# A change to a kernel

A Trainium2 kernel in raw Bass. Each change is traced through the code before it is run; then its result is given, and at the end why.

## The inputs

From the reference program:

~~~python
kernel_name = 'mk_decoder_postln_d2_seqx_r4_55ddc0'
~~~

The reference program's inputs, by name, type and shape:

~~~text
x: float32 [2, 1024, 256]
ctx_1024: float32 [2, 64, 256]
fside_BxSxS2_0: float32 [2, 1024, 64]
L0_attn_w_in: float32 [768, 256]
L0_attn_b_in: float32 [768]
L0_attn_conv_w: float32 [768, 3]
L0_attn_conv_b: float32 [768]
L0_attn_w1: float32 [64, 33]
L0_attn_b1: float32 [64]
L0_attn_w2: float32 [512, 64]
L0_attn_b2: float32 [512]
L0_attn_filt_bias: float32 [2, 256]
L0_attn_filt_decay: float32 [2, 256]
L0_attn_w_out: float32 [256, 256]
L0_attn_b_out: float32 [256]
L0_xattn_Wq: float32 [256, 256]
L0_xattn_bq: float32 [256]
L0_xattn_Wk: float32 [256, 256]
L0_xattn_bk: float32 [256]
L0_ffn_slot_init: float32 [64, 256]
L0_ffn_w1: float32 [512, 128]
L0_ffn_b1: float32 [128]
L0_ffn_w2: float32 [128, 64]
L0_ffn_b2: float32 [64]
L0_ffn_tau: float32 [1]
L0_ffn_Wih: float32 [768, 256]
L0_ffn_Whh: float32 [768, 256]
L0_ffn_bih: float32 [768]
L0_ffn_bhh: float32 [768]
L0_ffn_wq: float32 [256, 64]
L0_ffn_bq: float32 [64]
L0_ffn_wk: float32 [256, 64]
L0_ffn_bk: float32 [64]
L0_ffn_wv: float32 [256, 256]
L0_ffn_bv: float32 [256]
L0_ffn_ln_g: float32 [256]
L0_ffn_ln_b: float32 [256]
L0_ffn_wvp: float32 [256, 256]
L0_ffn_bvp: float32 [256]
L0_ffn_wo: float32 [256, 256]
L0_ffn_bo: float32 [256]
L1_attn_in_proj_w: float32 [768, 256]
L1_attn_in_proj_b: float32 [768]
L1_attn_out_proj_w: float32 [256, 256]
L1_attn_out_proj_b: float32 [256]
L1_xattn_Wq: float32 [256, 256]
L1_xattn_bq: float32 [256]
L1_xattn_Wk: float32 [256, 256]
L1_xattn_bk: float32 [256]
L1_xattn_Wv: float32 [256, 256]
L1_xattn_bv: float32 [256]
L1_xattn_beta_risk: float32 []
L1_xattn_beta_prio: float32 []
L1_xattn_beta_impl: float32 []
L1_ffn_gate_weight: float32 [32, 256]
L1_ffn_e_score_correction_bias: float32 [32]
L1_ffn_experts_gate_up: float32 [32, 256, 256]
L1_ffn_experts_down: float32 [32, 256, 128]
L1_ffn_shared_gate_w: float32 [256, 256]
L1_ffn_shared_up_w: float32 [256, 256]
L1_ffn_shared_down_w: float32 [256, 256]
~~~

## The kernel

This version passes the check below. Parts that the changes do not touch are left out, as marked.

~~~python
from contextlib import ExitStack
import math
import numpy as np
import concourse.bass as bass
from concourse import mybir
F32 = mybir.dt.float32
F32R = mybir.dt.float32r
ALU = mybir.AluOpType
ACT = mybir.ActivationFunctionType
AX = mybir.AxisListType
B, L, D = 2, 1024, 256
TOK = B * L
P = 128
TILES = TOK // P
UNITS = TILES // 2
GROUPS = TILES // 4
KD = D // P
BANK = 512
BLOCKS = L // P
CLASSES = BLOCKS
KEYS = 64
SLOTS, TOP_SLOTS = 64, 8
# ... lines 23 to 26 left out
EMB = 33
FREQ = 10.0
# ... lines 29 to 35 left out
NCOLS = _at
class Record:
    pass
class Steps:
    def __init__(self, eng, sem):
        self.eng, self.sem, self.n = eng, sem, 0
    def mark(self, ins):
        ins.then_inc(self.sem, 1)
        self.n += 1
        return self.n
    def wait(self, value=None):
        self.eng.wait_ge(self.sem, self.n if value is None else value)
    def chain(self, ins):
        self.mark(ins)
        self.wait()
def new_semaphore(nc, m, name):
    m.semaphores.append(nc.alloc_semaphore(name))
    return m.semaphores[-1]
# ... lines 54 to 57 left out
def col(m, name, j=0, rows=P):
    at = COLS[name][0] + j
    return m.cols[0:rows, at:at + 1]
def rows_of(vector, n=P):
    return vector.rearrange("(o n) -> o n", o=1).to_broadcast([n, vector.shape[0]])
def chunks(matrix):
    return matrix.rearrange("(k p) n -> p k n", p=P)
def norm_state(nc, m, scope, tag):
# ... lines 66 to 69 left out
    s.rstd = scope.enter_context(nc.sbuf_tensor(f"{tag}_rstd", [P, UNITS, 2], F32))
    s.shift = scope.enter_context(nc.sbuf_tensor(f"{tag}_shift", [P, UNITS, 2], F32))
    s.out_done, s.summed, s.stats, s.root, s.scaled, s.normed, s.turned, s.xt_done = (
        new_semaphore(nc, m, f"{tag}_{n}") for n in
        ("out_done", "summed", "stats", "root", "scaled", "normed", "turned", "xt_done"))
    return s
def norm_sum(v, dve, m, s, u, bank, first=lambda: None):
# ... lines 77 to 87 left out
def norm_root(a, m, s, u):
    a.wait_ge(s.stats, 2 * u + 2)
    a.activation(s.std[:, u, :], s.mv[:, u, :, 1], ACT.Sqrt, bias=m.eps[:, 0:1]).then_inc(s.root, 1)
def norm_scale(v, dve, s, u):
    v.wait_ge(s.root, u + 1)
    dve.chain(v.reciprocal(s.rstd[:, u, :], s.std[:, u, :]))
    v.scalar_tensor_tensor(s.shift[:, u, :], s.mv[:, u, :, 0], -1.0, s.rstd[:, u, :],
                           ALU.mult, ALU.mult).then_inc(s.scaled, 1)
def norm_apply(a, m, s, u):
    a.wait_ge(s.scaled, u + 1)
    for i in range(2):
        x = m.X[:, 2 * u + i, :]
        a.activation(x, x, ACT.Identity, bias=s.shift[:, u, i:i + 1],
                     scale=s.rstd[:, u, i:i + 1]).then_inc(s.normed, 1)
def norm_turn(t, m, s, u, banks):
# ... lines 103 to 105 left out
    out = m.PS[:, banks[u % 2], :].rearrange("p (k i t) -> p k i t", k=KD, i=2)
    for k in range(KD):
        for i in range(2):
            ins = t.transpose(out[:, k, i, :], m.X[:, 2 * u + i, k * P:(k + 1) * P], m.ident[:, :])
    ins.then_inc(s.turned, 1)
def norm_copy(a, m, s, u, banks):
# ... lines 112 to 138 stand in the diff
                pool.memset(padded[:, :, :, L + 1:L + 2], 0.0).then_inc(pads, 1)
                pool.memset(m.eps[:, :], EPS).then_inc(eps_set, 1)
                pool.memset(m.ones[:, :], 1.0).then_inc(eps_set, 1)
            @block.tensor
            def _(t):
                def project(c):
                    for g in range(GROUPS):
                        n = GROUPS * c + g
                        if c == 0:
                            t.wait_ge(xt_loaded[g], 16)
                        if n >= 4:
                            t.wait_ge(biased, n - 3)
                        for k in range(KD):
                            ins = t.matmul(m.PS[:, n % 4, :], W[:, k, c * P:(c + 1) * P],
                                           m.XT[:, k, g * BANK:(g + 1) * BANK], start=k == 0, stop=k == KD - 1)
                        ins.then_inc(product, 1)
                def turn(c):
                    t.wait_ge(tapped, 2 * c + 2)
                    for j in range(4):
# ... lines 158 to 178 stand in the diff
                            a.wait_ge(tapped, 2 * c - 2)
# ... lines 180 to 185 stand in the diff
                    a.activation(taps[:, c % 2, :, :], padded[:, c % 2, :, 1:L + 1], ACT.Identity,
# ... lines 187 to 192 stand in the diff
                        if n:
                            v.wait_ge(tapped, 2 * c + 1)
                        v.scalar_tensor_tensor(taps[:, c % 2, :, :], padded[:, c % 2, :, j:j + L],
                                               col(m, "conv_w", 3 * c + j), taps[:, c % 2, :, :],
                                               ALU.mult, ALU.add).then_inc(tapped, 1)
                def place(c):
                    for j in range(4):
                        v.wait_ge(turned, 4 * c + j + 1)
# ... lines 201 to 283 stand in the diff
    UPDATES = (4, 6, 2, 0, 1, 3, 5, 7)
    remade = lambda o, a: BLOCKS * (o - 1) + UPDATES.index(a) + 1
# ... lines 286 to 292 stand in the diff
        OD = [SUMS[:, 7 + i, :] for i in range(4)]
        G = [SUMS[:, i, :] for i in range(8)]
        ODD = sb("odd", [P, 2, BANK])
# ... lines 296 to 302 stand in the diff
            "spectra", "kept", "products", "joined", "inverses", "held", "sums", "combined", "added", "updated"))
# ... lines 304 to 313 stand in the diff
                    plus, minus = (1, 2) if sign > 0 else (2, 1)
                    t.matmul(m.PS[:, bank, :], M[:, c, 0, :], re, start=True, stop=False)
                    t.matmul(m.PS[:, bank, :], M[:, c, minus, :], im, start=False, stop=True)
                    t.matmul(m.PS[:, bank + 1, :], M[:, c, 0, :], im, start=True, stop=False)
                    return t.matmul(m.PS[:, bank + 1, :], M[:, c, plus, :], re, start=False, stop=True)
                def forward(n):
                    t.wait_ge(halves, 4 * (n + 1))
                    for i, c in enumerate(classes(n)):
                        if 0 < n <= PAIRS:
# ... lines 323 to 336 stand in the diff
                    for s in range(PAIRS + 1):
                        if s < PAIRS:
                            forward(PAIRS * (o + 1) + s)
                        if s >= 1:
                            inverse(PAIRS * o + s - 1)
            @block.scalar
            def _(a):
                def scale_evens(tr):
                    v = source(tr)
                    if tr == 1:
                        a.wait_ge(evened, 2 * PAIRS)
                    for dst, block_, factor in ((W4, 4, math.sqrt(0.5)), (S1, 6, sin(2, 0)), (C1, 6, cos(2, 0))):
                        if tr >= 2:
                            a.wait_ge(updated, remade(tr - 1, block_))
                        a.activation(dst, v(block_), ACT.Copy, scale=factor).then_inc(evens_scaled, 1)
# ... lines 352 to 390 left out
            def _(pool):
                own = Steps(pool, pstep)
                def start_evens(tr):
# ... lines 394 to 396 left out
                    own.mark(pool.tensor_tensor(PLUS, source(tr)(0), W4, ALU.add))
                    own.mark(pool.tensor_tensor(MINUS, source(tr)(0), W4, ALU.subtract))
                def even_sums(n):
                    if n % PAIRS == 0:
                        own.wait()
                    if n % PAIRS in (0, 2):
# ... lines 403 to 409 stand in the diff
                    pool.tensor_tensor(im, s, W4, ALU.add if j < 2 else ALU.subtract).then_inc(evened, 1)
                def join(r):
                    for i in range(2):
                        pool.wait_ge(products, 8 * r + 4 * i + 4)
                        pool.tensor_tensor(T[:, i, 0, :], T[:, i, 0, :], T[:, i, 1, :], ALU.subtract).then_inc(joined, 1)
                        pool.tensor_tensor(T[:, i, 2, :], T[:, i, 2, :], T[:, i, 3, :], ALU.add).then_inc(joined, 1)
# ... lines 416 to 424 left out
                for o in range(ORDERS):
                    start_evens(o + 1)
                    for s in range(PAIRS + 2):
                        if s < PAIRS:
                            even_sums(PAIRS * (o + 1) + s)
                        if 1 <= s <= PAIRS:
                            join(PAIRS * o + s - 1)
                        if s >= 2:
# ... lines 433 to 439 stand in the diff
                    if tr:
                        v.wait_ge(evened, 2 * PAIRS * tr)
                    v.scalar_tensor_tensor(C0, src, cos(2, 0), S1, ALU.mult, ALU.add).then_inc(mixed, 1)
                    v.scalar_tensor_tensor(S0, src, sin(2, 0), C1, ALU.mult, ALU.add).then_inc(mixed, 1)
                    v.wait_ge(mixed, 4 * tr + 2)
                    v.scalar_tensor_tensor(S1, src, cos(2, 0), S1, ALU.mult, ALU.subtract).then_inc(mixed, 1)
                    v.scalar_tensor_tensor(C1, src, sin(2, 0), C1, ALU.mult, ALU.subtract).then_inc(mixed, 1)
                def sum_odds(k):
                    tr, j = k // 2, k % 2
                    v.wait_ge(odds_scaled, 4 * (k + 1))
                    for dst, block_, factor in ((OD[0], 5, cos(5, j)), (OD[1], 7, cos(7, j)),
                                                (OD[2], 5, -sin(5, j)), (OD[3], 7, -sin(7, j))):
                        v.scalar_tensor_tensor(dst, source(tr)(block_), factor, dst, ALU.mult, ALU.add).then_inc(odd_summed, 1)
                    v.wait_ge(odd_summed, 4 * (k + 1))
                def split(n):
# ... lines 455 to 458 left out
                    for z in range(2):
                        if n % 2 == 0:
                            ins = v.tensor_tensor(ODD[:, z, :], OD[2 * z], OD[2 * z + 1], ALU.add)
                        else:
                            ins = v.tensor_tensor(ODD[:, z, :], OD[3 - 2 * z], OD[2 - 2 * z], ALU.subtract)
# ... lines 464 to 470 stand in the diff
                    v.tensor_tensor(two[:, 0, :], two[:, 0, :], ODD[:, 0, :], ALU.subtract).then_inc(halves, 1)
                    v.tensor_tensor(two[:, 1, :], ODD[:, 1, :], two[:, 1, :], ALU.add).then_inc(halves, 1)
                def multiply(r):
                    o = r // PAIRS
                    if r == 0:
                        v.wait_ge(kept, 4 * PAIRS)
                    for i, c in enumerate(classes(r)):
                        v.wait_ge(spectra, 2 * (PAIRS + r) + i + 1)
# ... lines 479 to 481 left out
                        for to, (vz, hz) in enumerate(((0, 0), (1, 1), (0, 1), (1, 0))):
                            v.tensor_tensor(T[:, i, to, :].rearrange("p (b n) -> p b n", b=B),
                                            m.PS[:, 2 * i + vz, :].rearrange("p (b n) -> p b n", b=B),
                                            h[hz], ALU.mult).then_inc(products, 1)
                def gather(k):
# ... lines 487 to 490 left out
                    one, two = ([Q[:, i, z, :] for z in range(4)] for i in range(2))
# ... lines 492 to 507 left out
                    for n, (a, g, factor) in enumerate(seconds):
                        v.wait_ge(added, 15 * k + n + 1)
                        v.scalar_tensor_tensor(Y[:, a, :], G[g], factor, Y[:, a, :], ALU.mult, ALU.add).then_inc(added, 1)
# ... lines 511 to 514 left out
                def update(o):
                    v.wait_ge(added, 30 * (o + 1))
                    for a in UPDATES:
                        v.tensor_tensor(m.V[:, 2, a, :], Y[:, a, :], m.V[:, o, a, :], ALU.mult).then_inc(updated, 1)
                    v.wait_ge(updated, BLOCKS * (o + 1))
# ... lines 520 to 522 left out
                for o in range(ORDERS):
                    at = PAIRS * (o + 1)
                    mix_evens(o + 1)
                    split(at)
                    split(at + 1)
                    multiply(at - PAIRS)
                    split(at + 2)
# ... lines 530 to 537 stand in the diff
    banks = (4, 5)
    with ExitStack() as scope:
        sem = lambda n: new_semaphore(nc, m, f"ho_{n}")
        W = scope.enter_context(nc.sbuf_tensor("ho_w", [P, KD, D], F32))
        bias = scope.enter_context(nc.sbuf_tensor("ho_bias", [P, D], F32))
        s = norm_state(nc, m, scope, "ho")
        loaded, step, biased, vturned, vcopied = (sem(n) for n in ("loaded", "step", "biased", "vturned", "vcopied"))
        xl = [sem(f"x{u}") for u in range(4)]
        x = d["x"].rearrange("(i p) d -> p i d", p=P)
        with nc.Block(no_gpsimd_drain=True) as block:
            @block.sync
            def _(sp):
                sp.dma_start(bias[:, :], rows_of(d["hy_b_out"])).then_inc(loaded, 16)
                sp.dma_start(W[:, :, :], chunks(d["hy_w_outT"])).then_inc(loaded, 16)
                for g in range(4):
                    sp.dma_start(m.X[:, 4 * g:4 * g + 4, :], x[:, 4 * g:4 * g + 4, :]).then_inc(xl[g], 16)
            @block.gpsimd
            def _(pool):
                pool.wait_ge(loaded, 32)
                for u in range(UNITS):
                    pool.wait_ge(xl[u // 2], 16)
                    xu = m.X[:, 2 * u:2 * u + 2, :]
                    pool.tensor_tensor(xu, xu, bias[:, :].unsqueeze(1).to_broadcast([P, 2, D]), ALU.add).then_inc(biased, 1)
            @block.tensor
            def _(t):
                def turn(u):
# ... lines 564 to 566 left out
                    for k in range(KD):
                        for i in range(2):
                            at = b * D + k * P
# ... lines 570 to 605 left out
            def _(v):
                dve = Steps(v, step)
                for u in range(UNITS + 1):
                    if u < UNITS:
                        v.wait_ge(biased, u + 1)
                        norm_sum(v, dve, m, s, u, u % 4)
                    if u >= 1:
                        norm_scale(v, dve, s, u - 1)
def cross_attend(nc, d, m, layer):
    BK = B * KEYS
# ... lines 616 to 618 left out
    with ExitStack() as scope:
        sem = lambda n: new_semaphore(nc, m, f"{tag}_{n}")
        sb = lambda n, shape: scope.enter_context(nc.sbuf_tensor(f"{tag}_{n}", shape, F32))
        WkT, Wq, ctxT = sb("wkT", [P, KD, D]), sb("wq", [P, KD, D]), sb("ctxT", [P, KD, BK])
        KT, A, bqk, VAL = sb("kT", [P, KD, BK]), sb("a", [P, KD, BK]), sb("bqk", [1, BK]), sb("val", [P, D])
        S, mx, den = sb("s", [P, 2, 4, KEYS]), sb("mx", [P, 2, 4]), sb("den", [P, 2, 4])
        W, WT = sb("w", [P, TILES, BK]), sb("wT", [P, 2, BANK])
        s = norm_state(nc, m, scope, tag)
        loaded, zeroed, step, keys, keyed, folded, ready, scored, shifted, raised, weighted, wturned, wcopied = (
            sem(n) for n in ("loaded", "zeroed", "step", "keys", "keyed", "folded", "ready", "scored", "shifted",
                             "raised", "weighted", "wturned", "wcopied"))
# ... lines 630 to 634 left out
        with nc.Block(no_gpsimd_drain=True) as block:
            @block.sync
            def _(sp):
                sp.dma_start(WkT[:, :, :], chunks(d[f"wkT{layer}"])).then_inc(loaded, 16)
                sp.dma_start(ctxT[:, :, :], chunks(d["ctxT"])).then_inc(loaded, 16)
                sp.dma_start(Wq[:, :, :], chunks(d[f"wq{layer}"])).then_inc(loaded, 16)
                if layer:
                    sp.dma_start(WvT[:, :, :], chunks(d["wvT"])).then_inc(loaded, 16)
                    sp.dma_start(bv[:, :], rows_of(d["bv"])).then_inc(loaded, 16)
                    sp.dma_start(beta[:, :], rows_of(d["betas"])).then_inc(loaded, 16)
                    sp.dma_start(table[:, :, :], d["table"].rearrange("(i p) n -> p i n", p=P)).then_inc(loaded, 16)
                else:
                    sp.dma_start(VAL[:, :], d["ctx"]).then_inc(loaded, 16)
            @block.gpsimd
            def _(pool):
                pool.memset(W[:, :, :], 0.0).then_inc(zeroed, 1)
                if layer:
                    pool.wait_ge(loaded, 16 * n_loads)
                    pool.tensor_tensor(beta[:, 0:1], beta[:, 0:1], beta[:, 1:2], ALU.add).then_inc(betas, 1)
                    pool.wait_ge(betas, 1)
                    pool.tensor_tensor(beta[:, 0:1], beta[:, 0:1], beta[:, 2:3], ALU.subtract).then_inc(betas, 1)
                    pool.wait_ge(betas, 2)
                    pool.tensor_scalar(table[:, :, :], table[:, :, :], beta[:, 0:1], 0.0, ALU.mult, ALU.add).then_inc(tabled, 1)
            @block.tensor
            def _(t):
# ... lines 660 to 677 left out
                def scores(g):
# ... lines 679 to 681 left out
                    for i in range(4):
                        out = m.PS[:, g % 2, i * KEYS:(i + 1) * KEYS]
                        at = (4 * g + i) * P
# ... lines 685 to 688 left out
                def attend(g):
# ... lines 690 to 696 left out
                    for u in (2 * g, 2 * g + 1):
                        if u >= 3:
                            t.wait_ge(s.summed, u - 2)
                        for i in range(2):
                            at = (2 * (u % 2) + i) * P
# ... lines 702 to 716 left out
            def _(a):
                a.wait_ge(keys, 1)
                for e in range(KD):
                    a.activation(KT[:, e, :], m.PS[:, 0, e * BK:(e + 1) * BK], ACT.Identity,
                                 bias=col(m, bias_k, e)).then_inc(keyed, 1)
# ... lines 722 to 740 left out
            def _(v):
# ... lines 742 to 748 left out
                def shift(g):
# ... lines 750 to 786 left out
        for part in SLOT_PARTS:
            part(nc, d, m)
def slot_route(nc, d, m):
    with ExitStack() as scope:
        sem = lambda n: new_semaphore(nc, m, f"sr_{n}")
        sb = lambda n, shape: scope.enter_context(nc.sbuf_tensor(f"sr_{n}", shape, F32))
        w1, w1m, w2, b2 = sb("w1", [P, KD, P]), sb("w1m", [P, KD, P]), sb("w2", [P, SLOTS]), sb("b2", [P, SLOTS])
        slots, tau, mean, bias = sb("slots", [SLOTS, D]), sb("tau", [P, 1]), sb("mean", [P, KD]), sb("bias", [P, 1])
        h, lg, rest = sb("h", [P, 2, BANK]), sb("lg", [P, 2, 4, SLOTS]), sb("rest", [P, 2, 4, SLOTS])
        top, ex, den = sb("top", [P, 2, 4, 8]), sb("ex", [P, 2, 4, SLOTS]), sb("den", [P, 2, 4])
        loaded, zeroed, step, summed, meaned, biasing, biased, hidden, active, routed, shifted, raised, weighted, turned, copied = (
            sem(n) for n in ("loaded", "zeroed", "step", "summed", "meaned", "biasing", "biased", "hidden", "active",
                             "routed", "shifted", "raised", "weighted", "turned", "copied"))
        tau_step = sem("tau")
        with nc.Block(no_gpsimd_drain=True) as block:
            @block.sync
            def _(sp):
                for dst, src in ((w1m[:, :, :], chunks(d["f_w1"][D:2 * D, :])), (w1[:, :, :], chunks(d["f_w1"][0:D, :])),
                                 (slots[:, :], d["slots2"][0:SLOTS, :]), (w2[:, :], d["f_w2"]), (b2[:, :], rows_of(d["f_b2"])),
                                 (tau[:, :], rows_of(d["f_tau"]))):
                    sp.dma_start(dst, src).then_inc(loaded, 16)
            @block.gpsimd
            def _(pool):
                pool.memset(m.AL[:, :, :], 0.0).then_inc(zeroed, 1)
# ... lines 811 to 913 left out
def slot_update(nc, d, m):
    R = B * SLOTS
    with ExitStack() as scope:
        sem = lambda n: new_semaphore(nc, m, f"su_{n}")
        sb = lambda n, shape: scope.enter_context(nc.sbuf_tensor(f"su_{n}", shape, F32))
# ... lines 919 to 926 left out
        loaded, step, zeroed, bo_added = sem("loaded"), sem("step"), sem("zeroed"), sem("bo_added")
# ... lines 928 to 937 left out
        with nc.Block(no_gpsimd_drain=True) as block:
            @block.sync
            def _(sp):
                for dst, src in loads:
                    sp.dma_start(dst, src).then_inc(loaded, 16)
            @block.gpsimd
            def _(pool):
                pool.memset(AB[:, :], 0.0).then_inc(zeroed, 1)
                pool.wait_ge(loaded, 16 * len(loads))
                pool.tensor_tensor(m.X[:, :, :], m.X[:, :, :], bo[:, :].unsqueeze(1).to_broadcast([P, TILES, D]),
                                   ALU.add).then_inc(bo_added, 1)
# ... lines 949 to 1071 left out
        step = new_semaphore(nc, m, "so_step")
        with nc.Block(no_gpsimd_drain=True) as block:
# ... lines 1074 to 1086 left out
            def _(a):
                norm_scalar_side(a, m, s, banks)
            @block.vector
            def _(v):
                norm_vector_side(v, Steps(v, step), m, s)
# ... lines 1092 to 1106 left out
def axis_attend(nc, d, m):
    J = TILES // B
    with ExitStack() as outer:
        OT = outer.enter_context(nc.sbuf_tensor("OT", [P, KD, TOK], F32))
        with ExitStack() as scope:
            sem = lambda n: new_semaphore(nc, m, f"aa_{n}")
            sb = lambda n, shape: scope.enter_context(nc.sbuf_tensor(f"aa_{n}", shape, F32))
# ... lines 1114 to 1122 left out
                def _(sp):
                    sp.dma_start(W[:, :, :], chunks(d["a_inT"])).then_inc(loaded, 16)
                    sp.dma_start(bias[:, :], rows_of(d["a_in_b"])).then_inc(loaded, 16)
# ... lines 1126 to 1155 left out
                def _(a):
                    for j in range(J + 2):
                        if j < J:
                            a.wait_ge(shifted, j + 1)
                            a.activation(S[:, j % 2], S[:, j % 2], ACT.Exp, scale=float(HD) ** -0.5).then_inc(raised, 1)
                        if j >= 2:
                            a.wait_ge(turned, j - 1)
                            a.activation(OTv[:, :, :, j - 2, :], m.PS[:, 6 + j % 2, :].rearrange("p (k s t) -> p k s t", k=KD, s=B),
                                         ACT.Identity).then_inc(copied, 1)
# ... lines 1165 to 1217 left out
        sem = lambda n: new_semaphore(nc, m, f"ao_{n}")
        W = scope.enter_context(nc.sbuf_tensor("ao_w", [P, KD, D], F32))
        bias = scope.enter_context(nc.sbuf_tensor("ao_bias", [P, D], F32))
        s = norm_state(nc, m, scope, "ao")
        loaded, step, biased = sem("loaded"), sem("step"), sem("biased")
        with nc.Block(no_gpsimd_drain=True) as block:
            @block.sync
            def _(sp):
                sp.dma_start(bias[:, :], rows_of(d["a_out_b"])).then_inc(loaded, 16)
                sp.dma_start(W[:, :, :], chunks(d["a_outT"])).then_inc(loaded, 16)
            @block.gpsimd
            def _(pool):
                pool.wait_ge(loaded, 32)
                for u in range(UNITS):
                    xu = m.X[:, 2 * u:2 * u + 2, :]
                    pool.tensor_tensor(xu, xu, bias[:, :].unsqueeze(1).to_broadcast([P, 2, D]), ALU.add).then_inc(biased, 1)
# ... lines 1234 to 1249 left out
            def _(a):
                norm_scalar_side(a, m, s, banks)
            @block.vector
            def _(v):
                dve = Steps(v, step)
                for u in range(UNITS + 1):
                    if u < UNITS:
                        v.wait_ge(biased, u + 1)
                        norm_sum(v, dve, m, s, u, u % 4)
                    if u >= 1:
                        norm_scale(v, dve, s, u - 1)
def expert_route(nc, d, m):
    GS = EXPERTS // GROUPS_E
    with ExitStack() as scope:
        sem = lambda n: new_semaphore(nc, m, f"er_{n}")
        sb = lambda n, shape: scope.enter_context(nc.sbuf_tensor(f"er_{n}", shape, F32))
# ... lines 1266 to 1269 left out
        loaded, step, logits, scored = sem("loaded"), sem("step"), sem("logits"), sem("scored")
        x_high, x_low = sem("x_high"), sem("x_low")
        with nc.Block(no_gpsimd_drain=True) as block:
            @block.gpsimd
            def _(pool):
                for g in range(GROUPS):
                    part = slice(g * BANK, (g + 1) * BANK)
                    pool.wait_ge(x_high, g + 1)
                    pool.tensor_tensor(m.XS[1][:, :, part], m.XT[:, :, part], m.XS[0][:, :, part].bitcast(F32),
                                       ALU.subtract).then_inc(x_low, 1)
            @block.sync
            def _(sp):
                sp.dma_start(gate[:, :, :], chunks(d["gateT"])).then_inc(loaded, 16)
                sp.dma_start(ebias[:, :], rows_of(d["e_bias"])).then_inc(loaded, 16)
            @block.tensor
            def _(t):
                t.wait_ge(loaded, 32)
                for i in range(TILES):
                    for k in range(KD):
                        ins = t.matmul(m.PS[:, 0, i * EXPERTS:(i + 1) * EXPERTS], m.XT[:, k, i * P:(i + 1) * P], gate[:, k, :],
                                       start=k == 0, stop=k == KD - 1)
                ins.then_inc(logits, 1)
            @block.scalar
            def _(a):
                for g in range(GROUPS):
                    part = slice(g * BANK, (g + 1) * BANK)
                    a.activation(m.XS[0][:, :, part], m.XT[:, :, part], ACT.Copy).then_inc(x_high, 1)
                a.wait_ge(logits, 1)
                a.activation(score[:, :, :], m.PS[:, 0, :].rearrange("p (i e) -> p i e", i=TILES), ACT.Sigmoid).then_inc(scored, 1)
# ... lines 1299 to 1337 left out
def experts(nc, d, m):
# ... lines 1339 to 1341 left out
    with ExitStack() as scope:
        sem = lambda n: new_semaphore(nc, m, f"ex_{n}")
        sb = lambda n, shape, dt=F32: scope.enter_context(nc.sbuf_tensor(f"ex_{n}", shape, dt))
# ... lines 1345 to 1347 left out
        SI, H = sb("si", [P, 2, BANK]), sb("h", [P, 2, BANK])
        HS = [sb(f"h{z}", [P, 2, BANK], F32R) for z in ("high", "low")]
        w_loaded, w_high, w_split = ([sem(f"{n}{h}") for h in range(2)] for n in ("loaded", "high", "split"))
        gu_done, silu_done, prod_done, high_done, h_done, down_done, acc_done = (
            sem(n) for n in ("gu", "silu", "prod", "high", "h", "down", "acc"))
        with nc.Block(no_gpsimd_drain=True) as block:
            @block.sync
            def _(sp):
                def load(it, h):
                    sp.dma_start(GU[h][:, :, :], d["guT"][2 * it + h].rearrange("(k p) n -> p k n", p=P)).then_inc(w_loaded[h], 16)
                    sp.dma_start(DN[h][:, :], d["dnT"][2 * it + h]).then_inc(w_loaded[h], 16)
                load(0, 0)
                load(0, 1)
                with sp.Fori(1, ROUNDS) as it:
                    for h in range(2):
                        sp.wait_ge(w_split[h], 2 * it)
                        load(it, h)
            @block.gpsimd
            def _(pool):
                def low_part(it, h):
                    pool.wait_ge(w_high[h], 2 * it + 2)
                    for dst, src in ((GUS[h], GU[h]), (DNS[h], DN[h])):
                        pool.tensor_tensor(dst[1][:], src[:], dst[0][:].bitcast(F32), ALU.subtract).then_inc(w_split[h], 1)
                with pool.Fori(0, ROUNDS) as it:
                    for h in range(2):
                        low_part(it, h)
# ... lines 1374 to 1478 left out
def last_norm(nc, d, m):
    out = d["out"].rearrange("(i p) d -> p i d", p=P)
    with ExitStack() as scope:
        s = norm_state(nc, m, scope, "ln")
        step, stored = new_semaphore(nc, m, "ln_step"), new_semaphore(nc, m, "ln_stored")
        with nc.Block(no_gpsimd_drain=True) as block:
            @block.sync
            def _(sp):
                for u in range(0, UNITS, 2):
                    sp.wait_ge(s.normed, 2 * u + 4)
                    sp.dma_start(out[:, 2 * u:2 * u + 4, :], m.X[:, 2 * u:2 * u + 4, :]).then_inc(stored, 16)
                sp.wait_ge(stored, 16 * UNITS // 2)
            @block.scalar
            def _(a):
                for u in range(UNITS + 1):
                    if u < UNITS:
                        norm_root(a, m, s, u)
                    if u >= 1:
                        norm_apply(a, m, s, u - 1)
            @block.vector
            def _(v):
                dve = Steps(v, step)
                for u in range(UNITS + 1):
                    if u < UNITS:
# ... lines 1503 to 1509 stand in the diff
        m = Record()
        m.semaphores = []
        sb = lambda n, shape: mem.enter_context(nc.sbuf_tensor(n, shape, F32))
        m.X, m.XT = sb("X", [P, TILES, D]), sb("XT", [P, KD, TOK])
        m.ident, m.cols, m.eps, m.ones = sb("ident", [P, P]), sb("cols", [P, NCOLS]), sb("eps", [P, 1]), sb("ones", [P, P])
# ... lines 1515 to 1530 stand in the diff
    t = np.arange(L, dtype=f4) / f4(L - 1)
    bands = np.arange(EMB, dtype=f4)
    arg = ((t[:, None] * bands[None, :]).astype(f4) * f4(FREQ)).astype(f4)
    peT = np.sin(arg.astype(np.float64)).astype(f4).T
    negt = -t.reshape(BLOCKS, P).T
    p, r, c = np.arange(P)[:, None, None], np.arange(P)[None, None, :], np.arange(CLASSES)[None, :, None]
    turn = (p * (2 * (c + 16 * r) + 1)) % (4 * L) * (np.pi / (2 * L))
    forward = np.stack([np.cos(turn), np.sin(turn), -np.sin(turn)], axis=2)
    inverse = np.ascontiguousarray(forward.transpose(3, 1, 2, 0)) / (L * L)
# ... lines 1540 to 1543 left out
    return np.concatenate([own, np.concatenate([gate, up], axis=1).transpose(0, 2, 1)])
# ... lines 1545 to 1547 left out
def kernel(**inputs):
# ... lines 1549 to 1551 left out
    cols = np.zeros((P, NCOLS), np.float32)
    for name, source in (("b_in", "L0_attn_b_in"), ("conv_b", "L0_attn_conv_b"), ("hy_b1", "L0_attn_b1"),
                         ("x0_bq", "L0_xattn_bq"), ("x0_bk", "L0_xattn_bk"), ("f_b1", "L0_ffn_b1"),
                         ("f_bq", "L0_ffn_bq"), ("f_bk", "L0_ffn_bk"), ("x1_bq", "L1_xattn_bq"), ("x1_bk", "L1_xattn_bk")):
        at, n = COLS[name]
        part = g[source].reshape(n, -1).T
        cols[:part.shape[0], at:at + n] = part
    at, n = COLS["conv_w"]
    cols[:, at:at + n] = g["L0_attn_conv_w"].reshape(6, P, 3).transpose(1, 0, 2).reshape(P, 18)
    x = g["x"].reshape(TOK, D)
    arrays = {
# ... lines 1563 to 1570 left out
        "slots2": np.tile(g["L0_ffn_slot_init"], (B, 1)), "slotsT2": np.tile(g["L0_ffn_slot_init"], (B, 1)).T,
# ... lines 1572 to 1589 left out
~~~

## The check

Each version is built for the chip and then run in the instruction-level simulator with its race detector on. The run must end, and the outputs must be finite and agree with the reference within bounds. A version can fail by a data race, a semaphore race, a deadlock, NaN or inf, wrong values, a read of memory that it has not written, or a refusal by the build. The simulator fills memory that was never written with NaN and refuses most reads of bytes that still belong to an earlier tile. The race detector takes semaphore waits and drains, with what follows from them, as order. Queue order serves between TensorE's matmuls and transposes, except in the row-tile case below; on another engine it does not order a compute instruction's write after an earlier compute instruction's read, whatever the distance. It also counts as data races, when nothing orders them, two engines on one PSUM bank and 32-partition quadrant, reads included; two matmuls from different row tiles of one tiling mode into one bank and quadrant; and two Pool instructions in which different Q7 cores both read or both write the same 16 partitions, the cores being counted from each operand's start partition. A wait on an engine's compute instruction covers its earlier compute instructions. Most reads of SBUF or PSUM bytes last written under another tensor's name are refused, padding included.

## Change 1, to the kernel above

~~~diff
--- before.py
+++ after.py
@@ -112,27 +112,48 @@
     a.wait_ge(s.turned, u + 1)
     a.activation(m.XT[:, :, 2 * u * P:(2 * u + 2) * P],
                  m.PS[:, banks[u % 2], :].rearrange("p (k t) -> p k t", k=KD), ACT.Identity).then_inc(s.xt_done, 1)
-def hyena_project(nc, d, m):
+def hyena_prepare(nc, d, m):
     C = 3 * D // P
+    H = m.H
+    two_pi = 2 * math.pi
+    hi = 6.28125
+    mid = float(np.float32(two_pi - hi))
+    lo = two_pi - hi - mid
+    magic = 1.5 * 2.0 ** 23
     with ExitStack() as scope:
         sem = lambda n: new_semaphore(nc, m, f"pj_{n}")
-        W = scope.enter_context(nc.sbuf_tensor("pj_w", [P, KD, 3 * D], F32))
-        padded = scope.enter_context(nc.sbuf_tensor("pj_padded", [P, 2, B, L + 2], F32))
-        taps = scope.enter_context(nc.sbuf_tensor("pj_taps", [P, 2, B, L], F32))
+        sb = lambda n, shape: scope.enter_context(nc.sbuf_tensor(f"pj_{n}", shape, F32))
+        W, padded, taps = sb("w", [P, KD, 3 * D]), sb("padded", [P, 2, B, L + 2]), sb("taps", [P, 2, B, L])
+        pe, w1, w2 = sb("pe", [EMB, L]), sb("w1", [EMB, 64]), sb("w2", [65, 2 * D])
+        negt, rate, shift = sb("negt", [P, BLOCKS]), sb("rate", [P, 2 * D]), sb("shift", [P, 2 * D])
+        arg, sine, decay = sb("arg", [64, L]), sb("sine", [65, L]), sb("decay", [P, 4, 2 * D])
+        turns = sine[0:64, :]
         loaded, xt_loaded, pads, eps_set = sem("loaded"), [sem(f"xt{g}") for g in range(GROUPS)], sem("pads"), sem("eps")
         product, biased, centre, tapped, turned, placed = (sem(n) for n in (
             "product", "biased", "centre", "tapped", "turned", "placed"))
+        mlp_loaded, rate_loaded, out_loaded = sem("mlp_loaded"), sem("rate_loaded"), sem("out_loaded")
+        one, hidden, step, reduced, sined, rated, decayed, drawn, filtered = (sem(n) for n in (
+            "one", "hidden", "step", "reduced", "sined", "rated", "decayed", "drawn", "filtered"))
         xT = chunks(d["xT"])
         with nc.Block(no_gpsimd_drain=True) as block:
             @block.sync
             def _(sp):
+                sp.dma_start(pe[:, :], d["peT"]).then_inc(mlp_loaded, 16)
+                sp.dma_start(w1[:, :], d["hy_w1T"]).then_inc(mlp_loaded, 16)
+                sp.dma_start(m.cols[:, :], d["cols"]).then_inc(mlp_loaded, 16)
                 sp.dma_start(W[:, :, :], chunks(d["hy_w_inT"])).then_inc(loaded, 16)
                 sp.dma_start(m.XT[:, :, 0:BANK], xT[:, :, 0:BANK]).then_inc(xt_loaded[0], 16)
-                sp.dma_start(m.cols[:, :], d["cols"]).then_inc(loaded, 16)
-                sp.dma_start(m.ident[:, :], d["ident"]).then_inc(loaded, 16)
+                sp.dma_start(rate[:, :], rows_of(d["hy_decay"])).then_inc(rate_loaded, 16)
+                sp.dma_start(negt[:, :], d["negt"]).then_inc(rate_loaded, 16)
                 for g in range(1, GROUPS):
                     sp.dma_start(m.XT[:, :, g * BANK:(g + 1) * BANK],
                                  xT[:, :, g * BANK:(g + 1) * BANK]).then_inc(xt_loaded[g], 16)
+                sp.dma_start(w2[0:64, :], d["hy_w2T"]).then_inc(out_loaded, 16)
+                sp.dma_start(w2[64:65, :], d["hy_b2"].rearrange("(o n) -> o n", o=1)).then_inc(out_loaded, 16)
+                sp.dma_start(shift[:, :], rows_of(d["hy_fbias"])).then_inc(out_loaded, 16)
+                sp.dma_start(m.ident[:, :], d["ident"]).then_inc(loaded, 16)
+                sp.dma_start(m.FW[:, :, :, :], d["forward"]).then_inc(m.transforms_loaded, 16)
+                sp.dma_start(m.IV[:, :, :, :], d["inverse"]).then_inc(m.transforms_loaded, 16)
             @block.gpsimd
             def _(pool):
                 pool.memset(padded[:, :, :, 0:1], 0.0).then_inc(pads, 1)
@@ -158,21 +179,39 @@
                         n = 4 * c + j
                         if n >= 4:
                             t.wait_ge(placed, n - 3)
+                        else:
+                            t.wait_ge(filtered, 5 + j)
                         for i in range(4):
                             at = (4 * (j % 2) + i) * P
                             ins = t.transpose(m.PS[:, 4 + j, i * P:(i + 1) * P],
                                               taps[:, c % 2, j // 2, at:at + P], m.ident[:, :])
                         ins.then_inc(turned, 1)
-                t.wait_ge(loaded, 48)
+                t.wait_ge(mlp_loaded, 48)
+                for g in range(2):
+                    t.matmul(m.PS[0:64, 4 + g, :], w1[:, :], pe[:, g * BANK:(g + 1) * BANK],
+                             start=True, stop=True).then_inc(hidden, 1)
+                t.wait_ge(loaded, 32)
                 project(0)
+                t.wait_ge(sined, 1)
+                t.wait_ge(one, 1)
+                t.wait_ge(out_loaded, 48)
+                for a in range(BLOCKS):
+                    if a >= 4:
+                        t.wait_ge(filtered, a - 3)
+                    t.matmul(m.PS[:, 4 + a % 4, :], sine[:, a * P:(a + 1) * P], w2[:, :],
+                             start=True, stop=True).then_inc(drawn, 1)
                 for c in range(C):
                     if c + 1 < C:
                         project(c + 1)
                     turn(c)
             @block.scalar
             def _(a):
-                a.wait_ge(loaded, 48)
-                for c in range(C):
+                def decays(first):
+                    for i in range(first, first + 4):
+                        if i >= 4:
+                            a.wait_ge(filtered, i - 3)
+                        a.activation(decay[:, i % 4, :], rate[:, :], ACT.Exp, scale=negt[:, i:i + 1]).then_inc(decayed, 1)
+                def bias(c):
                     for g in range(GROUPS):
                         a.wait_ge(product, GROUPS * c + g + 1)
                         if c >= 2 and g == 0:
@@ -180,6 +219,17 @@
                         at = 1 + BANK * (g % 2)
                         a.activation(padded[:, c % 2, g // 2, at:at + BANK], m.PS[:, (GROUPS * c + g) % 4, :],
                                      ACT.Identity, bias=col(m, "b_in", c)).then_inc(biased, 1)
+                a.wait_ge(rate_loaded, 32)
+                a.activation(rate[:, :], rate[:, :], ACT.Exp).then_inc(rated, 1)
+                a.wait_ge(rated, 1)
+                decays(0)
+                a.wait_ge(reduced, 1)
+                a.activation(sine[0:64, :], arg[:, :], ACT.Sin).then_inc(sined, 1)
+                a.wait_ge(loaded, 32)
+                for c in range(C):
+                    bias(c)
+                    if c == 0:
+                        decays(4)
                     a.wait_ge(biased, GROUPS * c + GROUPS)
                     if c >= 2:
                         a.wait_ge(turned, 4 * (c - 1))
@@ -187,6 +237,7 @@
                                  bias=col(m, "conv_b", c), scale=col(m, "conv_w", 3 * c + 1)).then_inc(centre, 1)
             @block.vector
             def _(v):
+                dve = Steps(v, step)
                 def tap(c):
                     v.wait_ge(centre, c + 1)
                     for n, j in enumerate((0, 2)):
@@ -201,83 +252,38 @@
                         at = (j // 2) * D + (c % 2) * P
                         v.tensor_copy(m.V[:, c // 2, 4 * (j % 2):4 * (j % 2) + 4, at:at + P],
                                       m.PS[:, 4 + j, :].rearrange("p (a c) -> p a c", a=4)).then_inc(placed, 1)
+                v.memset(sine[64:65, :], 1.0).then_inc(one, 1)
+                v.wait_ge(hidden, 2)
+                v.wait_ge(mlp_loaded, 48)
+                dve.chain(v.tensor_scalar(arg[:, :], m.PS[0:64, 4:6, :], col(m, "hy_b1", 0, 64), FREQ,
+                                          ALU.add, ALU.mult))
+                dve.chain(v.tensor_scalar(turns, arg[:, :], 1 / two_pi, magic, ALU.mult, ALU.add))
+                dve.chain(v.tensor_scalar(turns, turns, magic, None, ALU.subtract))
+                for part in (hi, mid, lo):
+                    dve.chain(v.scalar_tensor_tensor(arg[:, :], turns, -part, arg[:, :], ALU.mult, ALU.add))
+                pi = float(np.nextafter(np.float32(math.pi), np.float32(0)))
+                v.tensor_scalar(arg[:, :], arg[:, :], -pi, pi, ALU.max, ALU.min).then_inc(reduced, 1)
+                v.wait_ge(out_loaded, 48)
+                for a in range(BLOCKS):
+                    v.wait_ge(drawn, a + 1)
+                    v.wait_ge(decayed, a + 1)
+                    v.tensor_tensor(H[:, a, :], m.PS[:, 4 + a % 4, :], decay[:, a % 4, :], ALU.mult).then_inc(filtered, 1)
+                v.wait_ge(filtered, BLOCKS)
+                v.tensor_tensor(H[:, :, :], H[:, :, :], shift[:, :].unsqueeze(1).to_broadcast([P, BLOCKS, 2 * D]), ALU.add)
                 v.wait_ge(pads, 2)
-                v.wait_ge(loaded, 48)
+                v.wait_ge(loaded, 32)
                 tap(0)
                 for c in range(C):
                     if c + 1 < C:
                         tap(c + 1)
                     place(c)
-def hyena_filter(nc, d, m):
-    H = m.XT[:, :, :].rearrange("p k t -> p (k t)").rearrange("p (a n) -> p a n", n=BANK)
-    two_pi = 2 * math.pi
-    hi = 6.28125
-    mid = float(np.float32(two_pi - hi))
-    lo = two_pi - hi - mid
-    magic = 1.5 * 2.0 ** 23
-    with ExitStack() as scope:
-        sem = lambda n: new_semaphore(nc, m, f"fl_{n}")
-        sb = lambda n, shape: scope.enter_context(nc.sbuf_tensor(f"fl_{n}", shape, F32))
-        pe, w1, w2 = sb("pe", [EMB, L]), sb("w1", [EMB, 64]), sb("w2", [65, 2 * D])
-        negt, rate, shift = sb("negt", [P, BLOCKS]), sb("rate", [P, 2 * D]), sb("shift", [P, 2 * D])
-        arg, turns, sine, decay = sb("arg", [64, L]), sb("turns", [64, L]), sb("sine", [65, L]), sb("decay", [P, BLOCKS, 2 * D])
-        loaded, one, hidden, step, reduced, sined, rated, decayed, taps, filtered = (sem(n) for n in (
-            "loaded", "one", "hidden", "step", "reduced", "sined", "rated", "decayed", "taps", "filtered"))
-        with nc.Block(no_gpsimd_drain=True) as block:
-            @block.sync
-            def _(sp):
-                for dst, src in ((pe[:, :], d["peT"]), (w1[:, :], d["hy_w1T"]), (w2[0:64, :], d["hy_w2T"]),
-                                 (w2[64:65, :], d["hy_b2"].rearrange("(o n) -> o n", o=1)), (negt[:, :], d["negt"]),
-                                 (rate[:, :], rows_of(d["hy_decay"])), (shift[:, :], rows_of(d["hy_fbias"]))):
-                    sp.dma_start(dst, src).then_inc(loaded, 16)
-            @block.tensor
-            def _(t):
-                t.wait_ge(loaded, 112)
-                for g in range(2):
-                    t.matmul(m.PS[0:64, g, :], w1[:, :], pe[:, g * BANK:(g + 1) * BANK],
-                             start=True, stop=True).then_inc(hidden, 1)
-                t.wait_ge(sined, 1)
-                t.wait_ge(one, 1)
-                for a in range(BLOCKS):
-                    if a >= 4:
-                        t.wait_ge(filtered, a - 3)
-                    t.matmul(m.PS[:, 2 + a % 4, :], sine[:, a * P:(a + 1) * P], w2[:, :],
-                             start=True, stop=True).then_inc(taps, 1)
-            @block.scalar
-            def _(a_):
-                a_.wait_ge(loaded, 112)
-                a_.activation(rate[:, :], rate[:, :], ACT.Exp).then_inc(rated, 1)
-                a_.wait_ge(rated, 1)
-                for a in range(BLOCKS):
-                    a_.activation(decay[:, a, :], rate[:, :], ACT.Exp, scale=negt[:, a:a + 1]).then_inc(decayed, 1)
-                a_.wait_ge(reduced, 1)
-                a_.activation(sine[0:64, :], arg[:, :], ACT.Sin).then_inc(sined, 1)
-            @block.vector
-            def _(v):
-                dve = Steps(v, step)
-                v.memset(sine[64:65, :], 1.0).then_inc(one, 1)
-                v.wait_ge(hidden, 2)
-                v.wait_ge(loaded, 112)
-                dve.chain(v.tensor_scalar(arg[:, :], m.PS[0:64, 0:2, :], col(m, "hy_b1", 0, 64), FREQ,
-                                          ALU.add, ALU.mult))
-                dve.chain(v.tensor_scalar(turns[:, :], arg[:, :], 1 / two_pi, magic, ALU.mult, ALU.add))
-                dve.chain(v.tensor_scalar(turns[:, :], turns[:, :], magic, None, ALU.subtract))
-                for part in (hi, mid, lo):
-                    dve.chain(v.scalar_tensor_tensor(arg[:, :], turns[:, :], -part, arg[:, :], ALU.mult, ALU.add))
-                pi = float(np.nextafter(np.float32(math.pi), np.float32(0)))
-                v.tensor_scalar(arg[:, :], arg[:, :], -pi, pi, ALU.max, ALU.min).then_inc(reduced, 1)
-                for a in range(BLOCKS):
-                    v.wait_ge(taps, a + 1)
-                    v.wait_ge(decayed, a + 1)
-                    v.tensor_tensor(H[:, a, :], m.PS[:, 2 + a % 4, :], decay[:, a, :], ALU.mult).then_inc(filtered, 1)
-                    v.wait_ge(filtered, a + 1)
-                    v.tensor_tensor(H[:, a, :], H[:, a, :], shift[:, :], ALU.add)
-    m.H = H
 def hyena_convolve(nc, d, m):
     PAIRS = CLASSES // 2
     ORDERS = 2
     ORDER = (0, 3, 1, 2)
-    U = m.X[:, :, :].rearrange("p (s z) d -> p s (z d)", s=2).rearrange("p s (c r n) -> p s c r n", c=2, r=2)
+    pairs_of = lambda flat: flat.rearrange("p (s c r n) -> p s c r n", s=2, c=2, r=2)
+    UF, UV = pairs_of(m.XT[:, :, :].rearrange("p k t -> p (k t)")), pairs_of(m.X[:, :, :].rearrange("p i d -> p (i d)"))
+    U = lambda n: (UV if n >= PAIRS else UF)[:, n % 2]
     Y = m.XT[:, :, :].rearrange("p k t -> p (k t)").rearrange("p (a n) -> p a n", n=BANK)
     cos = lambda a, j: math.cos(math.pi * a * (2 * j + 1) / 16)
     sin = lambda a, j: math.sin(math.pi * a * (2 * j + 1) / 16)
@@ -286,7 +292,7 @@
     with ExitStack() as scope:
         sem = lambda n: new_semaphore(nc, m, f"cv_{n}")
         sb = lambda n, shape: scope.enter_context(nc.sbuf_tensor(f"cv_{n}", shape, F32))
-        FW, IV = sb("fw", [P, CLASSES, 3, P]), sb("iv", [P, CLASSES, 3, P])
+        FW, IV = m.FW, m.IV
         HS = sb("hs", [P, CLASSES, 2, 2 * D])
         SUMS = sb("sums", [P, 11, BANK])
         W4, PLUS, MINUS, C0, S1, S0, C1 = (SUMS[:, i, :] for i in range(7))
@@ -296,7 +302,7 @@
         T = sb("t", [P, 2, 4, BANK])
         Z = sb("z", [P, 2, 2, BANK])
         Q = sb("q", [P, 2, 4, BANK])
-        loaded, step, pstep = sem("loaded"), sem("step"), sem("pstep")
+        pstep = sem("pstep")
         evens_scaled, odds_scaled, mixed, evened, odd_summed, folded, halves = (sem(n) for n in (
             "evens_scaled", "odds_scaled", "mixed", "evened", "odd_summed", "folded", "halves"))
         spectra, kept, products, joined, inverses, held, sums, combined, added, updated = (sem(n) for n in (
@@ -304,10 +310,6 @@
         classes = lambda n: (ORDER[n % PAIRS], CLASSES - 1 - ORDER[n % PAIRS])
         source = lambda tr: (lambda a: m.V[:, 2, a, :]) if tr else (lambda a: m.H[:, a, :])
         with nc.Block(no_gpsimd_drain=True) as block:
-            @block.sync
-            def _(sp):
-                sp.dma_start(FW[:, :, :, :], d["forward"]).then_inc(loaded, 16)
-                sp.dma_start(IV[:, :, :, :], d["inverse"]).then_inc(loaded, 16)
             @block.tensor
             def _(t):
                 def complex_product(bank, M, c, re, im, sign):
@@ -323,14 +325,14 @@
                             t.wait_ge(kept, 4 * n - 2 + 2 * i)
                         elif n > PAIRS:
                             t.wait_ge(products, 8 * (n - PAIRS) - 4 + 4 * i)
-                        complex_product(2 * i, FW, c, U[:, n % 2, i, 0, :], U[:, n % 2, i, 1, :], -1).then_inc(spectra, 1)
+                        complex_product(2 * i, FW, c, U(n)[:, i, 0, :], U(n)[:, i, 1, :], -1).then_inc(spectra, 1)
                 def inverse(r):
                     for i, c in enumerate(classes(r)):
                         t.wait_ge(joined, 4 * r + 2 * i + 2)
                         if r >= 1:
                             t.wait_ge(held, 4 * r - 2 + 2 * i)
                         complex_product(4 + 2 * i, IV, c, T[:, i, 0, :], T[:, i, 2, :], 1).then_inc(inverses, 1)
-                t.wait_ge(loaded, 32)
+                t.wait_ge(m.transforms_loaded, 32)
                 for n in range(PAIRS):
                     forward(n)
                 for o in range(ORDERS):
@@ -403,7 +405,7 @@
                         pool.wait_ge(mixed, 4 * (n // PAIRS) + 2 + n % PAIRS)
                     if n >= 2:
                         pool.wait_ge(spectra, 2 * (n - 1))
-                    re, im = (U[:, n % 2, 1, z, :] for z in range(2))
+                    re, im = (U(n)[:, 1, z, :] for z in range(2))
                     j = ORDER[n % PAIRS]
                     base, c, s = (PLUS, C0, S0) if j in (0, 3) else (MINUS, C1, S1)
                     pool.tensor_tensor(re, base, c, ALU.add if j < 2 else ALU.subtract).then_inc(evened, 1)
@@ -433,7 +435,6 @@
                             sum_pair(PAIRS * o + s - 2)
             @block.vector
             def _(v):
-                dve = Steps(v, step)
                 def mix_evens(tr):
                     src = source(tr)(2)
                     v.wait_ge(evens_scaled, 3 * tr + 3)
@@ -464,7 +465,7 @@
                         ins.then_inc(folded, 1)
                     v.wait_ge(folded, 2 * n + 2)
                     v.wait_ge(evened, 2 * n + 2)
-                    one, two = U[:, n % 2, 0, :, :], U[:, n % 2, 1, :, :]
+                    one, two = U(n)[:, 0, :, :], U(n)[:, 1, :, :]
                     v.tensor_tensor(one[:, 0, :], two[:, 0, :], ODD[:, 0, :], ALU.add).then_inc(halves, 1)
                     v.tensor_tensor(one[:, 1, :], ODD[:, 1, :], two[:, 1, :], ALU.subtract).then_inc(halves, 1)
                     v.wait_ge(halves, 4 * n + 2)
@@ -530,8 +531,8 @@
                     multiply(at - PAIRS + 1)
                     split(at + 3)
                     multiply(at - PAIRS + 2)
+                    multiply(at - PAIRS + 3)
                     gather(2 * o)
-                    multiply(at - PAIRS + 3)
                     gather(2 * o + 1)
                     update(o)
 def hyena_out(nc, d, m):
@@ -1503,7 +1504,7 @@
                         norm_sum(v, dve, m, s, u, None)
                     if u >= 1:
                         norm_scale(v, dve, s, u - 1)
-STAGES = [hyena_project, hyena_filter, hyena_convolve, hyena_out, cross_attend_0, slot_mixer, axis_attend,
+STAGES = [hyena_prepare, hyena_convolve, hyena_out, cross_attend_0, slot_mixer, axis_attend,
           cross_attend_1, expert_route, experts, last_norm]
 def build(nc, d):
     with ExitStack() as mem:
@@ -1515,16 +1516,19 @@
         m.PS = mem.enter_context(nc.psum_tensor("PS", [P, 8, BANK], F32))
         with ExitStack() as hyena:
             m.V = hyena.enter_context(nc.sbuf_tensor("V", [P, 3, BLOCKS, B * D], F32))
-            for stage in STAGES[:4]:
+            m.FW, m.IV = (hyena.enter_context(nc.sbuf_tensor(n, [P, CLASSES, 3, P], F32)) for n in ("FW", "IV"))
+            m.transforms_loaded = new_semaphore(nc, m, "transforms_loaded")
+            m.H = m.X[:, :, :].rearrange("p i d -> p (i d)").rearrange("p (a n) -> p a n", n=BANK)
+            for stage in STAGES[:3]:
                 stage(nc, d, m)
         m.C = sb("C", [P, TILES, ALL_E])
-        for stage in STAGES[4:6]:
+        for stage in STAGES[3:5]:
             stage(nc, d, m)
         end_layer(nc, m)
-        for stage in STAGES[6:8]:
+        for stage in STAGES[5:7]:
             stage(nc, d, m)
         m.XS = [mem.enter_context(nc.sbuf_tensor(f"XT_{z}", [P, KD, TOK], F32R)) for z in ("high", "low")]
-        for stage in STAGES[8:]:
+        for stage in STAGES[7:]:
             stage(nc, d, m)
 def constants():
     f4 = np.float32
~~~

### Trace

1. The hunks, in the diff's order.
 - `hyena_project` and `hyena_filter` merge into `hyena_prepare`: one scope, `turns` aliases `sine[0:64]`, `decay` has 4 slots, new semaphores, DMAs regrouped.
 - TensorE: hidden matmuls into banks 4 and 5, filter matmuls into banks 4 to 7, `turn` waits on `filtered`.
 - ScalarE: `decays`, `Sin` and `bias(c)` interleaved.
 - VectorE: the filter work comes before `tap(0)`, and one wide add of `shift` replaces eight.
 - Convolve: `U(n)` lies in XT for n < 4 and in X otherwise; FW, IV and their semaphore move out; `dve` goes; `multiply(...+3)` moves before `gather(2 * o)`.
 - Build: `m.H` is a view of X, and the stage slices shift.

2. Load counts. `mlp_loaded` has pe, w1 and cols, 48. `loaded` has W and ident, 32. `rate_loaded` has 32, `out_loaded` w2 twice and shift, 48, and `transforms_loaded` 32. Every wait asks for the full total, so no partial DMA count is trusted, which is the danger the Trainium skill's DMA page describes. Does ScalarE read `m.cols` without a wait on `mlp_loaded`? It first waits `reduced` and then `product`, and their producers waited for 48. VectorE waits for 48 itself. Ordered.

3. PSUM banks 4 to 7. Hidden matmuls write `m.PS[0:64, 4 + g, :]`. VectorE reads 4:6 after `hidden` 2. The first filter matmul waits `sined` 1, which follows `reduced`, which follows that read on VectorE. For a=4 the wait is `filtered` 1, so the multiply that read bank 4 is done; for a=7 it is `filtered` 4. `turn(0)` waits `filtered` 5+j: multiply a=4+j read bank 4+j. For j=3 that is 8, bank 7. From c=1 on `placed` guards as before. `project` stays in banks 0 to 3. The K=33 and K=65 matmuls into bank 4 have `sined` between them, so row tiles do not meet there either.

4. `sine` and `arg`. VectorE writes `turns` (partitions 0 to 63 of `sine`) through chained steps; its last reader, part `lo`, is chained before the clamp that marks `reduced`. ScalarE then overwrites `sine[0:64]`. Row 64 comes from the memset marked `one`. The matmuls wait on both. No old value of `turns` can be read, and none of the 65 rows is unwritten.

5. `decay` slots. i=0 to 3 fill slots 0 to 3. i=4 waits `filtered` 1, whose multiply read slot 0 after `decayed` 1; i=7 waits `filtered` 4. `rate` is exponentiated in place and `rated` is awaited. Write-after-read and write-after-write are both covered.

6. Can the prepare stage lock up? ScalarE: `decays(0)`, `Sin`, `bias(0)` needing `product` 1 to 4, then `decays(4)`. TensorE: hidden, `project(0)`, then filter matmuls needing `sined`. VectorE: multiplies 0 to 3 need `drawn` 1 to 4 and `decayed` 1 to 4, neither needing `decays(4)`. `filtered` 1 releases both matmul 4 and decay 4. `project(1)` needs `biased` 1 to 4, already issued by `bias(0)`. `tap(0)` needs `centre` 1, which ScalarE reaches after `decays(4)`; `turn(0)` needs `tapped` 2. After that the order is the old pipeline's. No cycle.

7. H in X. The multiplies write all eight blocks, `filtered` 8 is awaited, and the add runs in place with `shift` broadcast over blocks, loaded under `out_loaded` 48. The stage has no other user of X. The add carries no mark; its readers are in the next block, as with the earlier filter's last add.

8. Convolve, U over H. `pairs_of` has 2·2·2·512 = 4096 columns, the size of X and of XT. n=0..3 use XT, whose last readers were project matmuls in the earlier block. `even_sums(4)` writes X blocks 2 and 3. Are H readers still running? It waits `mixed` 6, an instruction of `mix_evens(1)`, which waits `evened` 8. VectorE's transform-0 sums come earlier on its queue, and they waited `evens_scaled` and `odds_scaled`, so ScalarE's H reads are done. Pool's own read of block 0 precedes `evened`, which VectorE awaits before writing blocks 0 and 1. The wait covers earlier instructions, so H is dead by then.

9. Slot reuse and Y. `even_sums(6)` waits `spectra` 10, which covers forward(4), the last reader of X slot 0. Y overlays XT: its writes belong to gather(0), after multiply(0) waited `spectra` 9 and later, so forward(0) to forward(3) have finished with XT. For order 1, n is 8 to 11 and stays in X, away from Y.

10. `multiply(3)` before `gather(0)`: does it need anything gather(0) frees? It needs forward(7), fed by split(7) and `products` of multiply(2), both earlier on VectorE. T reuse, whose waits are left out, would need at most inverse(2), which needs join(2) and `held` 8. Pool issues join(2) at s=3, ahead of sum_pair(1). `held` 8 belongs to pair 1, and gather(0) consumes pairs 0 and 1, so that hold cannot wait for gather(0). sum_pair(2), which may await Q from gather(0), sits after both. No cycle; `products` keeps its order of counts.

11. FW and IV. Their DMAs start in the first block; TensorE waits 32 in convolve before any use. The tensors live in the `hyena` scope under their own names, so no earlier tensor shares the bytes. In convolve the space total is the old one, because the 24576 bytes only moved. Prepare holds 65856 scratch bytes beside about 108 KB resident, below 208 KiB. The semaphore count grows by one. No printed convolve line still uses `dve`, `step` or `loaded`; the unprinted ones cannot be checked.

12. Stage slices: 10 stages, cuts at 3, 5 and 7 match the old 4, 6 and 8 with one stage fewer. `m.H` and `m.transforms_loaded` exist before the first stage runs.

13. Nothing found fails. The riskiest new access is `even_sums(4)` writing into X over H; `pool.wait_ge(mixed, 4 * (n // PAIRS) + 2 + n % PAIRS)`, behind VectorE's `evened` wait, closes it. The moved `multiply` comes second and closes on the Pool order. The forecast is a pass, with the left-out lines of convolve as the remaining doubt.

Verdict before the run: it passes the check (chance of passing: 85 in 100).

### Result

The version passed the check.

## Why change 1 passed

A near version failed with a data race:

~~~text
RaceCondition: Serialization hazard (Pool instruction with Q7 core 4 writing SBUF partitions 64-79 then Pool instruction with Q7 core 0 writing SBUF partitions 64-79): the earlier instruction is Pool instruction #8 and engine Pool is only synchronized with Pool instructions through #4 when the current instruction issues; two Q7 cores both reading, or both writing, the same 16 SBUF partitions at the same time can corrupt data and hang the Pool engine (seen on trn2 hardware). Make the Pool engine wait for the earlier instruction's completion before it issues the current one.
Earlier instruction:
[cut]
~~~

From that version to this one:

~~~diff
--- before.py
+++ after.py
@@ -161,5 +161,4 @@
                 pool.memset(m.eps[:, :], EPS).then_inc(eps_set, 1)
                 pool.memset(m.ones[:, :], 1.0).then_inc(eps_set, 1)
-                pool.memset(sine[64:65, :], 1.0).then_inc(one, 1)
             @block.tensor
             def _(t):
@@ -254,4 +253,5 @@
                         v.tensor_copy(m.V[:, c // 2, 4 * (j % 2):4 * (j % 2) + 4, at:at + P],
                                       m.PS[:, 4 + j, :].rearrange("p (a c) -> p a c", a=4)).then_inc(placed, 1)
+                v.memset(sine[64:65, :], 1.0).then_inc(one, 1)
                 v.wait_ge(hidden, 2)
                 v.wait_ge(mlp_loaded, 48)
~~~

The easy place to break is the row of ones that the K=65 filter matmuls need, at partition 64 of `sine`. In the passing version VectorE writes it with `v.memset(sine[64:65, :], 1.0).then_inc(one, 1)`, and TensorE waits with `t.wait_ge(one, 1)`.

The near version put that memset at the end of Pool's queue, behind `pool.memset(m.ones[:, :], 1.0)`, with no wait between. The rule is in the message and the check: two Q7 cores must not both write the same 16 partitions unless Pool waits for the earlier instruction or an explicit drain comes between the instructions, the cores being counted from each operand's start partition. A memset over 128 partitions starts at 0, so core 4 writes 64-79. One that starts at 64 gives those partitions to core 0. That is the message's pair of cores. The earlier instruction is cut: likely `m.ones`, or a neighbouring 128-partition memset. The bytes differ, but the partitions are enough. With the row on VectorE, Pool's printed memsets there all start at partition 0, so one core serves each group.

The other large risk is U over H in X. `even_sums(4)` waits `mixed` 6, behind VectorE's wait for `evened` 8, so the transform-0 readers are done.

On a chip. No chip run of this version is shown, and a pass in the simulator leaves that open.

The trace in hindsight. The forecast was right. Step 8 decided most: `mixed` 6 and `evened` 8 do order the reuse of X, and steps 3 to 6 close the banks, slots and stage order. The recount agrees: 65856 scratch bytes, 24576 for FW and IV, one semaphore more, `spectra` 10 for `even_sums(6)`.

Step 4 covers row 64 only with "the memset marked `one`"; it never asks which engine writes it or what the Q7 cores would do, the point the near version failed on. Step 10 rests on left-out lines for T reuse, `held` and `gather`, and step 11 for leftover uses of `dve`. The pass settles those doubts for the simulator.

To carry over. When a merge places a memset that starts at a partition other than 0, check which engine issues it: on Pool, beside an unawaited memset that starts at 0 and reaches those partitions, different Q7 cores write the same 16 partitions.
